# A change to a kernel

A Trainium2 kernel in raw Bass. Each change is traced through the code before it is run; then its result is given, and at the end why.

## The inputs

From the reference program:

~~~python
kernel_name = 'mk_xattn_ffn_d2_seqx_r4_2d2a1c'
~~~

The reference program's inputs, by name, type and shape:

~~~text
x: float32 [8, 256, 256]
ctx_1024: float32 [8, 256, 256]
L0_xattn_igate_w: float32 [8, 768]
L0_xattn_igate_b: float32 [8]
L0_xattn_fgate_w: float32 [8, 768]
L0_xattn_fgate_b: float32 [8]
L0_xattn_norm_w: float32 [256]
L0_ffn_Wg: float32 [256, 32]
L0_ffn_W1: float32 [32, 256, 128]
L0_ffn_W2: float32 [32, 128, 256]
L0_ffn_W3: float32 [32, 256, 128]
L0_ffn_Ws1: float32 [256, 256]
L0_ffn_Ws2: float32 [256, 256]
L0_ffn_Ws3: float32 [256, 256]
L1_xattn_pe: float32 [512, 64]
L1_xattn_W_in: float32 [256, 256]
L1_xattn_b_in: float32 [256]
L1_xattn_g_ln: float32 [256]
L1_xattn_beta_ln: float32 [256]
L1_xattn_Wp1: float32 [64, 320]
L1_xattn_bp1: float32 [320]
L1_xattn_Wp2: float32 [320, 256]
L1_xattn_bp2: float32 [256]
L1_xattn_a: float32 [1]
L1_xattn_g1: float32 [256]
L1_xattn_be1: float32 [256]
L1_xattn_W1a: float32 [256, 512]
L1_xattn_b1a: float32 [512]
L1_xattn_W1b: float32 [512, 256]
L1_xattn_b1b: float32 [256]
L1_xattn_g2: float32 [256]
L1_xattn_be2: float32 [256]
L1_xattn_W2a: float32 [256, 512]
L1_xattn_b2a: float32 [512]
L1_xattn_W2b: float32 [512, 256]
L1_xattn_b2b: float32 [256]
L1_ffn_w_router: float32 [256, 8]
L1_ffn_w_gating: float32 [256, 8]
L1_ffn_w_gate: float32 [8, 256, 1024]
L1_ffn_w_up: float32 [8, 256, 1024]
L1_ffn_w_down: float32 [8, 1024, 256]
~~~

## The kernel

This version passes the check below. Parts that the changes do not touch are left out, as marked.

~~~python
import concourse.bass as bass
from concourse import mybir
from contextlib import ExitStack
F32 = mybir.dt.float32
F32R = mybir.dt.float32r
BF16 = mybir.dt.bfloat16
U32 = mybir.dt.uint32
I32 = mybir.dt.int32
ALU = mybir.AluOpType
ACT = mybir.ActivationFunctionType
AXX = mybir.AxisListType.X
P = 128
B, SEQ, D = 8, 256, 256
NT = B * SEQ // P
# ... lines 15 to 19 left out
BLK = 512
UW = 3 * BLK
EPS = 1e-5
ARENA = 212800 // 64 * 64
U_FA, U_FB, U_L1 = 1, 3, 5
N_L1 = 32
TILES = B * SEQ * TOPK // P + E0
PAIRS = TILES // 2
EW = 3 * D
RING = 6
SLOT = (3, 4, 5, 0, 1, 2)
FAR = float(1 << 20)
# ... lines 32 to 39 stand in the diff
        base = (nc.sbuf_base + 63) // 64 * 64
        ctx.enter_context(nc.sbuf_tensor("arena", [P, ARENA], mybir.dt.uint8))
        top = [base]
        start, end = {}, {}
        def at(name, shape, dt=F32, off=None):
            n = 2 if dt == BF16 else 4
            for s in shape[1:]:
                n *= s
            n = (n + 63) // 64 * 64
            if off is None:
                off = top[0]
                top[0] += n
            start[name], end[name] = off, off + n
            return nc.alloc_sbuf_tensor_at(name, shape, dt, offset=off)
        x = at("x", [P, NT, D])
        dcw = at("dcw", [P, NT, D])
        ya = at("ya", [P, NT, D])
        xn = at("xn", [P, NT, D])
        xTH = at("xTH", [P, 2, NT * P], F32R)
        xTL = at("xTL", [P, 2, NT * P], F32R)
        wS = at("wS", [P, 2, UW])
        wH = at("wH", [P, 2, UW], F32R)
        wL = at("wL", [P, 2, UW], F32R)
        sg = at("sg", [P, 2, 512])
        hF = at("hF", [P, 2, 512])
        hH = at("hH", [P, 2, 512], F32R)
        hL = at("hL", [P, 2, 512], F32R)
        tF = at("tF", [P, 2, 512])
        ident = at("ident", [P, P])
        bcv = at("bcv", [P, 7, D])
        cols = at("cols", [P, 19])
        sc0 = at("sc0", [P, NT, E0])
        sc1 = at("sc1", [P, NT, E0])
        sc2 = at("sc2", [P, NT, E0])
        sc3 = at("sc3", [P, NT, E0])
        selm = at("selm", [P, NT, E0], BF16)
        cw2 = at("cw2", [P, NT, 16])
        st = at("st", [P, NT, 6])
        mv = at("mv", [P, NT, 2])
# ... lines 79 to 100 left out
        tri = at("tri", [P, 2, P], BF16)
# ... lines 102 to 122 left out
        eS = at("eS", [P, 3, EW])
# ... lines 124 to 130 left out
        Dm = at("Dm", [P, 2, 384], F32, end["cx"])
        Cm = at("Cm", [P, 3, 384], F32, end["Dm"])
        rg = at("rg", [P, 256], F32, start["sc0"])
        r1 = at("r1", [P, 256], F32, end["rg"])
        r2 = at("r2", [P, 256], F32, end["r1"])
        r3 = at("r3", [P, 256], F32, end["r2"])
        rF = at("rF", [P, 256], F32, end["r3"])
        rM = at("rM", [P, 256], F32, end["rF"])
        AE = at("AE", [P, 256], F32, end["rM"])
        ones = at("ones", [P, 256], F32, end["AE"])
# ... lines 141 to 146 stand in the diff
        xl = at("xl", [P, 4, 2, D], F32, start["ya"])
        yo = at("yo", [P, 4, 2, D], F32, end["xl"])
        rhH = at("rhH", [P, 2, 2, P], F32R, start["sg"])
        rhL = at("rhL", [P, 2, 2, P], F32R, end["rhH"])
        rs_ = at("rs_", [P, 2, 2, P], F32, start["hF"])
        rh = at("rh", [P, 2, 2, P], F32, end["rs_"])
        cmpt = at("cmpt", [1, TILES, E0], F32, start["dcw"])
        upf = at("upf", [1, PAIRS + 4], F32, end["cmpt"])
        downf = at("downf", [1, PAIRS + 4], F32, end["upf"])
        downw = at("downw", [1, PAIRS + 4], I32, end["downf"])
# ... lines 157 to 183 left out
        ps = ctx.enter_context(nc.psum_tensor("ps", [P, 8, 512], F32))
        def sem(name):
            return ctx.enter_context(nc.semaphore(name))
# ... lines 187 to 192 left out
        stage_loaded = [sem("stage0_loaded"), sem("stage1_loaded")]
# ... lines 194 to 197 left out
        dve_step = sem("dve_step")
# ... lines 199 to 243 left out
        xT_done = sem("xT_done")
        xT_copied = sem("xT_copied")
        xT_high = sem("xT_high")
        xT_low = sem("xT_low")
        gate_split = sem("gate_split")
        logitsT_done = sem("logitsT_done")
        logitsT_copied = sem("logitsT_copied")
        logits_done = sem("logits_done")
        shifted_done = sem("shifted_done")
        exp_done = sem("exp_done")
# ... lines 254 to 260 stand in the diff
        slots_done = sem("slots_done")
        table_done = sem("table_done")
        zero_done = sem("zero_done")
        zeros_stored = sem("zeros_stored")
# ... lines 265 to 275 left out
        tM_done = sem("tM_done")
        tHT_done = sem("tHT_done")
        tH_high = sem("tH_high")
        tH_low = sem("tH_low")
        tY_done = sem("tY_done")
        tile_done = sem("tile_done")
        gathered = [sem(f"gathered{i}") for i in range(4)]
        combined = sem("combined")
        w_high = sem("w_high")
        w_low = sem("w_low")
        up_done = sem("up_done")
        silu_done = sem("silu_done")
        mul_done = sem("mul_done")
        h_high = sem("h_high")
        shared_low = sem("shared_low")
        h_low = sem("h_low")
        down_done = sem("down_done")
        evac_done = sem("evac_done")
# ... lines 294 to 297 left out
        def wait_low(eng, value):
            if not isinstance(value, int) or value > U8:
                eng.wait_ge(h_low, value - U8)
            elif value > 0:
                eng.wait_ge(shared_low, value)
        def pairs_done(k):
            return 0 if isinstance(k, int) and k <= 0 else k * 2 + 1
        def f32(ap):
            return ap.bitcast(F32)
        def blocks(t, slot, plain):
            v = t[:, slot, :].rearrange("p (a c) -> p a c", c=BLK)
            return v[:, 0:3:2, :] if plain else v
        @block.sync
        def _(sp):
# ... lines 312 to 351 left out
        def _(dve):
            steps = [0]
            def link(ins):
                steps[0] += 1
                ins.then_inc(dve_step, 1)
                dve.wait_ge(dve_step, steps[0])
            lns = [0]
            def layernorm(src, dst, counted=False, between=None):
# ... lines 360 to 381 left out
            def statistics(src, g):
                for n in range(4 * g, 4 * g + 4):
                    last = dve.bn_stats(st[:, n, :], src[:, n, :])
                link(last)
            def layernorm_group(src, dst, g, signal):
                tiles = range(4 * g, 4 * g + 4)
                rstd_group(src, g)
                for n in tiles:
                    last = dve.tensor_scalar(dst[:, n, :], src[:, n, :], mv[:, n, 0:1], rs[:, n:n + 1], ALU.subtract, ALU.mult)
                    if signal:
                        last.then_inc(norm_done, 1)
                if not signal:
                    link(last)
# ... lines 395 to 494 left out
            def high_parts(r, groups=range(4)):
                for j in range(2 * groups[0], 2 * groups[-1] + 2):
                    g, c = j // 2, j % 2
                    dve.wait_ge(xT_copied, 8 * r + j + 1)
                    dve.tensor_copy(xTH[:, c, g * 512:(g + 1) * 512], tF[:, j % 2, :]).then_inc(xT_high, 1)
            def step(n, b, muls):
                if muls is not None:
                    wait_low(dve, n - 1)
                    dve.wait_ge(silu_done, n + 1)
                    dve.tensor_tensor(hF[:, b, :], sg[:, b, :], ps[:, 2 + b, :], ALU.mult).then_inc(mul_done, 1)
                    dve.wait_ge(mul_done, n + 1 - muls)
                else:
                    dve.wait_ge(silu_done, n + 1)
                wait(dve, down_done, n - 1)
                dve.tensor_copy(hH[:, b, :], hF[:, b, :]).then_inc(h_high, 1)
            def evacuate(m, n, g, pair, dst, scale):
                dve.wait_ge(down_done, n + 1)
                wait(dve, evac_done, m * 4)
                for t in range(4):
                    tile = 4 * g + t
                    acc = ps[:, 4 + 2 * pair + t // 2, (t % 2) * 256:(t % 2) * 256 + 256]
                    if scale is None:
                        last = dve.tensor_tensor(dst[:, tile, :], acc, dst[:, tile, :], ALU.add)
                    else:
                        last = dve.scalar_tensor_tensor(dst[:, tile, :], acc, scale(tile), dst[:, tile, :], ALU.mult, ALU.add)
                    last.then_inc(evac_done, 1)
# ... lines 521 to 630 left out
            def tile_low(q, b):
                dve.wait_ge(tT_high, q + 1)
                wait(dve, tU_done, q - 1)
                dve.tensor_tensor(hL[:, b, :], ps[:, b, :], f32(hH[:, b, :]), ALU.subtract).then_inc(tT_low, 1)
            def tile_mul(q, b):
                dve.wait_ge(tS_done, q + 1)
                wait(dve, tHT_done, q - 1)
                dve.tensor_tensor(rh[:, b, :, :], rs_[:, b, :, :], ps[:, 2 + b, :].rearrange("p (t c) -> p t c", t=2)[:, :, P:],
                                  ALU.mult).then_inc(tM_done, 1)
            def hidden_low(q, b):
                dve.wait_ge(tH_high, q + 1)
                wait(dve, tile_done, pairs_done(q - 1))
                dve.tensor_tensor(rhL[:, b, :, :], ps[:, 4 + b, 0:D].rearrange("p (t c) -> p t c", t=2), f32(rhH[:, b, :, :]),
                                  ALU.subtract).then_inc(tH_low, 1)
            def tile_out(q, b, ring, stored):
                dve.wait_ge(tile_done, pairs_done(q + 1))
                if stored is not None:
                    dve.wait_ge(tile_stored[ring], stored)
                dve.tensor_copy(yo[:, ring, :, :], ps[:, 6 + b, :].rearrange("p (t d) -> p t d", t=2)).then_inc(tY_done, 1)
# ... lines 650 to 652 left out
            def body(it, first=False, last=False):
                for j in range(4):
# ... lines 655 to 660 left out
                    if not (first and j == 0):
                        ring = (j + 3) % 4
                        filled = it if j else it - 1
                        tile_out(q - 1, (j + 1) % 2, ring, None if first or (isinstance(filled, int) and filled < 1) else filled * 16)
            body(0, first=True)
            body(1)
            with dve.Fori(2, PAIRS // 4 - 1) as it:
# ... lines 668 to 714 stand in the diff
            dve.wait_ge(logits_done, 2)
            link(dve.tensor_reduce(sm[:, :, :], l1, AXX, ALU.max))
            link(dve.tensor_tensor(s1, l1, smb, ALU.subtract))
            dve.tensor_scalar(s1[:, :, 1, :], s1[:, :, 1, :], 10.0, None, ALU.mult).then_inc(shifted_done, 1)
            dve.wait_ge(exp_done, 2)
            link(dve.tensor_reduce(sm[:, :, :], s1, AXX, ALU.add))
            link(dve.reciprocal(sm[:, :, :], sm[:, :, :]))
            link(dve.tensor_tensor(s1, s1, smb, ALU.mult))
            link(dve.tensor_tensor(sc1[:, :, 0:8], s1[:, :, 0, :], s1[:, :, 1, :], ALU.mult))
# ... lines 724 to 730 left out
            def expert_step(it, local):
                n, b = it * 16 + (8 * U_L1 + local), local % 2
                wait_low(dve, n - 1)
                dve.wait_ge(silu_done, n + 1)
                dve.tensor_tensor(hF[:, b, :], sg[:, b, :], ps[:, 2 + b, :], ALU.mult).then_inc(mul_done, 1)
                dve.wait_ge(mul_done, n + 1 - PLAIN)
                wait(dve, down_done, n - 1)
# ... lines 738 to 744 stand in the diff
                dve.wait_ge(down_done, it * 16 + (8 * U_L1 + 2 * pair + 2))
                wait(dve, evac_done, m * 4 - 12)
                for t in (2 * half, 2 * half + 1):
                    tile = pair % 4 * 4 + t
                    acc = ps[:, 4 + 2 * (pair % 2) + t // 2, (t % 2) * D:(t % 2) * D + D]
                    dve.scalar_tensor_tensor(x[:, tile, :], acc, cw2[:, tile, bass.ds(it, 1)], x[:, tile, :],
                                             ALU.mult, ALU.add).then_inc(evac_done, 1)
# ... lines 752 to 765 left out
        def _(act):
            lns = [0]
            def deviation():
                lns[0] += 1
                act.wait_ge(var_done, lns[0])
                act.activation(sd[:, :], ve[:, :], ACT.Sqrt).then_inc(std_done, 1)
            def deviation_group(g):
                lns[0] += 1
                act.wait_ge(var_done, lns[0])
                act.activation(sd[:, 4 * g:4 * g + 4], ve[:, 4 * g:4 * g + 4], ACT.Sqrt).then_inc(std_done, 1)
            def mix_copy(j, dst):
                act.wait_ge(mixT_done, j + 1)
                act.activation(dst, ps[:, j % 4, :], ACT.Identity).then_inc(mixT_copied, 1)
# ... lines 779 to 809 left out
            act.wait_ge(head_var, B)
            act.activation(rstd[:, :, :, :], var[:, :, :, :], ACT.Ln).then_inc(head_rstd, 1)
            act.wait_ge(head_rstd, 1)
            act.activation(rstd[:, :, :, :], rstd[:, :, :, :], ACT.Exp, scale=-0.5).then_inc(head_rstd, 1)
            act.activation(ea[:, :], alog[:, :], ACT.Exp).then_inc(window_done, 1)
            act.wait_ge(window_done, 1)
            act.activation(wnd[:, :], nl[:, :], ACT.Exp, scale=ea[:, :]).then_inc(window_done, 1)
# ... lines 817 to 822 left out
            act.activation(ea[:, :], alog[:, :], ACT.Copy).then_inc(window_done, 1)
            act.wait_ge(filtF_done, 1)
            act.activation(WF[0:FT, :, :].rearrange("p e d -> p (e d)"), ps[0:FT, 0:4, :].rearrange("p a c -> p (a c)"),
                           ACT.Copy).then_inc(filtF_copied, 1)
            for g in range(4):
                deviation_group(g)
            def transposed(r, gain=None, offset=None, groups=range(4)):
                for j in range(2 * groups[0], 2 * groups[-1] + 2):
                    c = j % 2
                    act.wait_ge(xT_done, 8 * r + j + 1)
                    wait(act, xT_high, 8 * r + j - 1)
                    wait(act, xT_low, 8 * r + j - 1)
                    if gain is None:
                        last = act.activation(tF[:, c, :], ps[:, j % 4, :], ACT.Identity)
                    else:
                        last = act.activation(tF[:, c, :], ps[:, j % 4, :], ACT.Identity,
                                              scale=cols[:, gain + c:gain + c + 1], bias=cols[:, offset + c:offset + c + 1])
                    last.then_inc(xT_copied, 1)
            def copy_logits(q, width):
                for g in range(4):
                    act.wait_ge(logitsT_done, 4 * q + g + 1)
# ... lines 844 to 851 stand in the diff
                wait(act, mul_done, n - 1 - muls)
                act.wait_ge(up_done, n + 1)
                act.activation(sg[:, b, :], ps[:, b, :], ACT.Silu).then_inc(silu_done, 1)
            deviation()
# ... lines 856 to 859 left out
            act.wait_ge(stage_loaded[0], 16)
            act.activation(sH[:, :], sS[:, :], ACT.Copy).then_inc(w_high, 1)
            for i in range(8):
                silu(i, i % 2, 0)
            def inverse_copy(q):
                for h in range(2):
                    act.wait_ge(inv_done, 2 * (q + 1))
                    act.activation(dcw[:, 4 * q + h:4 * q + 4:2, :], ps[:, 4 + 2 * (q % 2) + h, :].rearrange("p (b d) -> p b d", b=2),
                                   ACT.Copy).then_inc(inv_copied, 1)
            def spectrum_copy(n):
                act.wait_ge(zF_done, n + 1)
                wait(act, prod_dve, n - 1)
                act.activation(Zs[0:FT, n % 2, :, :], ps[0:FT, 0:4, :], ACT.Copy).then_inc(zF_copied, 1)
            act.wait_ge(table_done, 1)
            act.wait_ge(qk_done, B * NH)
            spectrum_copy(0)
            act.wait_ge(shared_low, 8)
            act.wait_ge(down_done, 8)
            act.activation(WG[0:FT, :, :], WF[0:FT, :, :], ACT.Copy).then_inc(filter_moved, 1)
# ... lines 879 to 895 left out
            def tile_high(q, b):
                act.wait_ge(tT_done, q + 1)
                wait(act, tU_done, q - 1)
                act.activation(hH[:, b, :], ps[:, b, :], ACT.Copy).then_inc(tT_high, 1)
            def tile_silu(q, b):
                act.wait_ge(tU_done, q + 1)
                wait(act, tM_done, q - 1)
                act.activation(rs_[:, b, :, :], ps[:, 2 + b, :].rearrange("p (t c) -> p t c", t=2)[:, :, 0:P], ACT.Silu).then_inc(tS_done, 1)
            def hidden_high(q, b):
                act.wait_ge(tHT_done, q + 1)
                wait(act, tile_done, pairs_done(q - 1))
                act.activation(rhH[:, b, :, :], ps[:, 4 + b, 0:D].rearrange("p (t c) -> p t c", t=2), ACT.Copy).then_inc(tH_high, 1)
            act.wait_ge(scattered, 64 * 16)
            act.wait_ge(evac_done, 4 * M_FA)
# ... lines 910 to 927 left out
                        store_pair(q - 2, (j + 2) % 4)
            body(0, first=True)
            with act.Fori(1, PAIRS // 4 - 1) as it:
                body(it)
# ... lines 932 to 957 stand in the diff
            act.activation(s1, s1, ACT.Exp).then_inc(exp_done, 1)
            def experts(it, last):
                for local in range(16):
                    silu(it * 16 + (8 * U_L1 + local), local % 2, PLAIN)
                    if local == 2:
                        split_high(it * 2 + (U_L1 + 1), 0, it * 16 + 16 * (U_L1 // 2 + 2))
                    if local == 10 and not last:
                        split_high(it * 2 + (U_L1 + 2), 1, it * 16 + 16 * (U_L1 // 2 + 2))
# ... lines 966 to 969 left out
        def _(pool):
            steps = [0]
            def link(ins):
                steps[0] += 1
                ins.then_inc(pool_step, 1)
                pool.wait_ge(pool_step, steps[0])
# ... lines 976 to 985 left out
            pool.tensor_tensor(id2[:, :], ident[:, 0:64], ident[:, 64:128], ALU.add).then_inc(id2_done, 1)
# ... lines 987 to 1014 left out
            def low_parts(r, groups=range(4)):
                for j in range(2 * groups[0], 2 * groups[-1] + 2):
                    g, c = j // 2, j % 2
                    pool.wait_ge(xT_high, 8 * r + j + 1)
                    pool.tensor_tensor(xTL[:, c, g * 512:(g + 1) * 512], tF[:, j % 2, :],
                                       f32(xTH[:, c, g * 512:(g + 1) * 512]), ALU.subtract).then_inc(xT_low, 1)
            def add_bias(r, which, g):
                pool.wait_ge(norm_done, NT * (r + 1) + 4 * g + 4)
                t = ya[:, 4 * g:4 * g + 4, :]
                pool.tensor_tensor(t, t, bcv[:, which:which + 1, :].to_broadcast([P, 4, D]), ALU.add).then_inc(bias_added, 1)
            def split_low(u, slot, plain=False):
                pool.wait_ge(w_high, u + 1)
                pool.tensor_tensor(blocks(wL, slot, plain), blocks(wS, slot, plain), f32(blocks(wH, slot, plain)),
                                   ALU.subtract).then_inc(w_low, 1)
            def low(n, b):
                pool.wait_ge(h_high, n + 1)
                pool.tensor_tensor(hL[:, b, :], hF[:, b, :], f32(hH[:, b, :]), ALU.subtract).then_inc(h_low, 1)
            def split_expert(e):
                high, low_ = eHL[:, SLOT[e % RING], 0, :], eHL[:, SLOT[e % RING], 1, :]
                if e >= RING:
                    pool.wait_ge(tile_done, pool.value_load(ptab[0:1, e - RING:e - RING + 1], min_val=1, max_val=TILES + 1))
                pool.wait_ge(estage_loaded[e % 3], e // 3 * 16 + 16)
                pool.tensor_tensor(high, eS[:, e % 3, :], zcol[:, :].to_broadcast([P, EW]), ALU.add).then_inc(ew_high, 1)
                pool.wait_ge(ew_high, e + 1)
                pool.tensor_tensor(low_, eS[:, e % 3, :], f32(high), ALU.subtract).then_inc(ew_ready, 1)
            low_parts(0)
            pool.wait_ge(w_high, 1)
            pool.tensor_tensor(sL[:, :], sS[:, :], f32(sH[:, :]), ALU.subtract).then_inc(w_low, 1)
            pool.wait_ge(zeros_stored, 16 * (TILES * D // UW))
            def scatter(count):
                for _ in range(count):
# ... lines 1046 to 1048 left out
                    pool.indirect_dma_start(xs_d, bass.IndirectOffsetOnAxis(ap=idS[:, n, k:k + 1], axis=0), xn[:, n, :], None,
                                            bounds_check=TILES * P - 1, oob_is_err=False).then_inc(scattered, 16)
# ... lines 1051 to 1054 left out
            pool.wait_ge(evac_done, 4 * M_FA)
            for e in range(E0):
                if e == 3:
                    pool.wait_ge(prod_dve, 8)
                    pool.wait_ge(zF_done, 8)
                split_expert(e)
# ... lines 1061 to 1087 stand in the diff
                    split_low(it * 2 + (U_L1 + 2), 1)
            with pool.Fori(0, N_L1 // 2 - 1) as it:
                experts(it, False)
            experts(N_L1 // 2 - 1, True)
        @block.tensor
        def _(pe):
            pe.wait_ge(const_loaded, 13 * 16)
            pe.wait_ge(ctx_loaded, 16)
            for j in range(16):
                src, g, c = (cx, xn)[j // 8], j % 8 // 2, j % 2
# ... lines 1098 to 1117 left out
            def scores(i):
# ... lines 1119 to 1129 left out
                pe.matmul(ps[:, 2 + i % 2, 256:384], sel[:, i, :], MHL[:, P:SEQ], start=False, stop=True,
                          skip_group_check=True).then_inc(arg_done, 1)
# ... lines 1132 to 1177 left out
            def transposes(r):
                for j in range(8):
                    g, c = j // 2, j % 2
                    if j >= 4:
                        pe.wait_ge(xT_copied, 8 * r + j - 3)
                    pe.wait_ge(norm_done, NT * (r + 1) + 4 * g + 4)
                    for t in range(4):
                        last = pe.transpose(ps[:, j % 4, t * P:(t + 1) * P], xn[:, 4 * g + t, c * P:(c + 1) * P], ident[:, :])
                    last.then_inc(xT_done, 1)
# ... lines 1187 to 1204 left out
            def up(n, local, u, slot, muls):
                g, c, b = local % 8 // 2, local % 2, local % 2
                if local % 8 == 0:
                    pe.wait_ge(w_low, u + 1)
                wait(pe, silu_done, n - 1)
                if muls is not None:
                    wait(pe, mul_done, n - 1 - muls)
                for half in range(2 if muls is not None else 1):
                    q = 0
                    for k in range(2):
                        col = half * BLK + k * D + c * P
                        for w, s, v in ((wH, sH, xTH), (wL, sL, xTH), (wH, sH, xTL)):
                            last = pe.matmul(ps[:, 2 * half + b, :], piece(w, s, slot, col, P), v[:, k, g * 512:(g + 1) * 512],
                                             start=q == 0, stop=q == 5)
                            q += 1
                last.then_inc(up_done, 1)
            def down(n, local, m, slot, pair, opens, closes):
                c, b = local % 2, local % 2
                wait_low(pe, n + 1)
                if opens:
                    wait(pe, evac_done, (m - 1) * 4)
                for t in range(4):
                    o = ps[:, 4 + 2 * pair + t // 2, (t % 2) * D:(t % 2 + 1) * D]
                    col = 2 * BLK + c * D
                    for q, (h, w, s) in enumerate(((hH, wH, sH), (hL, wH, sH), (hH, wL, sL))):
                        last = pe.matmul(o, h[:, b, t * P:(t + 1) * P], piece(w, s, slot, col, D),
                                         start=(opens and t % 2 == 0 and q == 0), stop=(closes and q == 2), skip_group_check=True)
                last.then_inc(down_done, 1)
# ... lines 1233 to 1301 left out
            def hidden_transpose(q, b):
                pe.wait_ge(tM_done, q + 1)
                wait(pe, tH_low, q - 1)
# ... lines 1305 to 1307 left out
            def tile_down(q, b, v):
                offs = [place(v >> 10), place(v >> 15)]
                pe.wait_ge(tH_low, q + 1)
                wait(pe, tY_done, q - 1)
                for t in range(2):
# ... lines 1313 to 1316 left out
                    last.then_inc(tile_done, 1)
# ... lines 1318 to 1322 left out
            pe.sem_inc(tile_done, 1)
# ... lines 1324 to 1327 left out
            for it in range(PAIRS // 4):
                v = ahead
                for j in range(4):
                    q = 4 * it + j
                    if q + 2 < PAIRS:
                        tile_transpose(q + 2, j % 2, (j + 2) % 4, (q + 2) // 4 * 16 + 16)
                    if q + 1 < PAIRS:
                        tile_up(q + 1, (j + 1) % 2, v[j])
                    if j == 2 and it + 2 <= PAIRS // 4:
                        ahead = load_words(it + 2)
                    hidden_transpose(q, j % 2)
# ... lines 1339 to 1359 stand in the diff
            def expert_down(it, local):
                down(it * 16 + (8 * U_L1 + local), local, it * 8 + (M_L1 + local // 2), 1 - local // 8, local // 2 % 2,
                     local % 2 == 0, local % 2 == 1)
            def experts(it, last):
# ... lines 1364 to 1375 left out
def constants(np):
# ... lines 1377 to 1382 left out
    pos = np.arange(2 * P)
# ... lines 1384 to 1392 left out
    tri = np.stack([(t < s) * 1.0, np.ones((P, P))], 1)
    nl = -np.stack([2 * p, 2 * (p + P), 2 * p + 1, 2 * (p + P) + 1], 1)
    f = np.float32
    return {"ident": np.eye(P).astype(f), "fz": forward(p).astype(f), "fw": fw.astype(f), "gi": gfull.astype(f),
            "maskT": mask, "tri": tri, "nl": nl.astype(f), "iot": np.tile(np.arange(E0), (P, 1)).astype(f),
            "tilen": np.tile(np.arange(TILES), (P, 1)).astype(f)}
def kernel(**inputs):
# ... lines 1400 to 1404 left out
    I = {k: np.asarray(v) for k, v in inputs.items()}
# ... lines 1406 to 1409 left out
    A = constants(np)
# ... lines 1411 to 1415 left out
    A["gbias"] = np.concatenate([np.tile(I["L0_xattn_igate_b"], B), np.tile(I["L0_xattn_fgate_b"], B)]).reshape(P, 1)
# ... lines 1417 to 1442 left out
    A = {k: np.ascontiguousarray(v) for k, v in A.items()}
# ... lines 1444 to 1448 left out
~~~

## The check

Each version is built for the chip and then run in the instruction-level simulator with its race detector on. The run must end, and the outputs must be finite and agree with the reference within bounds. A version can fail by a data race, a semaphore race, a deadlock, NaN or inf, wrong values, a read of memory that it has not written, or a refusal by the build. The simulator fills memory that was never written with NaN and refuses most reads of bytes that still belong to an earlier tile.

## Change 1, to the kernel above

~~~diff
--- before.py
+++ after.py
@@ -32,8 +32,10 @@
 U8 = 8
 PLAIN = 32
 M_FA = 4
-M_FB = M_FA + 8
-M_L1 = M_FB + 8
+M_L1 = M_FA + 8
+FIRST = 8
+BLOCKS = (("A", 0), ("A", 1), ("B", 0), ("A", 2), ("B", 1), ("A", 3), ("B", 2), ("B", 3))
+TURNS = (("A", 0), ("A", 1), ("B", 0), ("A", 2), ("B", 1), ("L", 0), ("A", 3), ("B", 2), ("L", 1), ("B", 3), ("L", 2), ("L", 3))
 def build(nc, dram, out_d):
     ctx = ExitStack()
     with ctx:
@@ -141,6 +143,25 @@
         MHL = at("MHL", [P, 256], F32R, end["ones"])
         id2 = at("id2", [P, 64], F32, end["MHL"])
         hC = at("hC", [P, B, 512], F32, start["xn"])
+        xnA = at("xnA", [P, 4, D], F32, start["xn"])
+        xnB = at("xnB", [P, 4, D], F32, end["xnA"])
+        xnL = at("xnL", [P, 4, D], F32, end["xnB"])
+        fH = at("fH", [P, 2, 2, BLK], F32R, start["eS"])
+        fL0 = at("fL0", [P, 2, BLK], F32R, end["xnL"])
+        fL1 = at("fL1", [P, 2, BLK], F32R, start["sg"])
+        bT = at("bT", [P, 2, D], F32R, start["bcv"])
+        oT = at("oT", [P, P], F32R, start["tri"])
+        bf = at("bf", [P, 2, D], F32R, start["sc1"])
+        bh = at("bh", [P, 2, D], F32, start["sc3"])
+        v8 = at("v8", [P, 8], F32, start["sc2"])
+        h8 = at("h8", [P, 8], F32, end["v8"])
+        y8 = at("y8", [P, 8], F32, end["h8"])
+        u8 = at("u8", [P, 8], F32, end["y8"])
+        scA = at("scA", [P, NT], F32, end["u8"])
+        ofA = at("ofA", [P, NT], F32, end["scA"])
+        scN = at("scN", [P, 3, NT], F32, end["ofA"])
+        ofN = at("ofN", [P, 3, NT], F32, end["scN"])
+        assert end["fH"] <= end["eS"] and end["fL0"] <= end["xn"] and end["ofN"] <= end["sc2"] and end["oT"] <= end["tri"]
         eHL = at("eHL", [P, RING, 2, EW], F32R, start["wS"])
         assert end["eHL"] <= end["wL"]
         eFlat = eHL[:, :, :, :].rearrange("p r a c -> p (r a c)")
@@ -254,7 +275,11 @@
         chosen_done = sem("chosen_done")
         counts_done = sem("counts_done")
         cw_done = sem("cw_done")
-        bias_added = sem("bias_added")
+        bias_ready = sem("bias_ready")
+        scaled = {k: sem("scaled" + k) for k in "ABL"}
+        normed = {k: sem("normed" + k) for k in "ABL"}
+        block_added = sem("block_added")
+        residual_added = sem("residual_added")
         xs_d = nc.dram_tensor("slots_in", (TILES * P, D), F32, kind="Internal").ap()
         ys_d = nc.dram_tensor("slots_out", (TILES * P, D), F32, kind="Internal").ap()
         counts_read = sem("counts_read")
@@ -668,47 +693,123 @@
                 body(it)
             body(PAIRS // 4 - 1, last=True)
             tile_out(PAIRS - 1, 1, 3, (PAIRS // 4 - 1) * 16)
-            for n in range(NT):
+            def turn(kind, g):
+                return TURNS.index((kind, g))
+            def combine(n):
                 dve.wait_ge(gathered[n % 4], 64 * (n // 4 + 1))
                 for k in range(TOPK):
                     last = dve.scalar_tensor_tensor(x[:, n, :], yg[:, n % 4, k, :], wk[:, n, k:k + 1], x[:, n, :], ALU.mult, ALU.add)
                     if k < TOPK - 1:
                         link(last)
                 last.then_inc(combined, 1)
-                if n % 4 == 1 and n > 4:
-                    high_parts(1, [n // 4 - 1])
-                if n % 4 == 3:
-                    g = n // 4
-                    dve.wait_ge(combined, n + 1)
-                    layernorm_group(x, ya, g, False)
-                    layernorm_group(ya, xn, g, True)
-            high_parts(1, [3])
-            def dense(u0, m0, biases, after):
-                for i in range(16):
-                    step(8 * u0 + i, i % 2, None)
-                    if i % 2 == 0 and i:
-                        g = i // 2 - 1
-                        if g < 4:
-                            dve.wait_ge(bias_added, biases + g + 1)
-                        evacuate(m0 + g, 8 * u0 + i - 1, g % 4, g % 2, ya, None)
-                    if i > 10 and i % 2:
-                        after(i // 2 - 5)
-                evacuate(m0 + 7, 8 * u0 + 15, 3, 1, ya, None)
-                after(3)
-            def times_filtered(g):
-                t = ya[:, 4 * g:4 * g + 4, :]
-                dve.wait_ge(evac_done, 4 * (M_FB - 3 + g))
-                link(dve.tensor_tensor(t, t, dcw[:, 4 * g:4 * g + 4, :], ALU.mult))
-                statistics(ya, g)
-            def add_residual(g):
-                t = x[:, 4 * g:4 * g + 4, :]
-                dve.wait_ge(evac_done, 4 * (M_L1 - 3 + g))
-                link(dve.tensor_tensor(t, t, ya[:, 4 * g:4 * g + 4, :], ALU.add))
-                statistics(x, g)
-            dense(U_FA, M_FA, 0, times_filtered)
-            layernorm(ya, xn, counted=True, between=2)
-            dense(U_FB, M_FB, 4, add_residual)
-            layernorm(x, xn, counted=True, between=3)
+            def inverse_root(w):
+                v, h, y, u = v8[:, 0:w], h8[:, 0:w], y8[:, 0:w], u8[:, 0:w]
+                link(dve.tensor_scalar(h.bitcast(I32), v.bitcast(I32), 1, None, ALU.logical_shift_right))
+                link(dve.tensor_scalar(y.bitcast(I32), h.bitcast(I32), -1.0, 1597463007.0, ALU.mult, ALU.add))
+                for _ in range(3):
+                    link(dve.tensor_tensor(u, y, y, ALU.mult))
+                    link(dve.scalar_tensor_tensor(u, u, -0.5, v, ALU.mult, ALU.mult))
+                    link(dve.scalar_tensor_tensor(y, u, 1.5, y, ALU.add, ALU.mult))
+            def scales(kind, src, g):
+                r = slice(4 * g, 4 * g + 4)
+                j = "ABL".index(kind)
+                statistics(src, g)
+                for n in range(4 * g, 4 * g + 4):
+                    last = dve.bn_aggr(mv[:, n, :], st[:, n, :])
+                link(last)
+                link(dve.tensor_scalar(v8[:, 0:4], mv[:, r, 1], EPS, None, ALU.add))
+                if kind == "A":
+                    link(dve.reciprocal(u8[:, 0:4], v8[:, 0:4]))
+                    link(dve.tensor_tensor(u8[:, 0:4], u8[:, 0:4], mv[:, r, 1], ALU.mult))
+                    link(dve.tensor_scalar(v8[:, 4:8], u8[:, 0:4], EPS, None, ALU.add))
+                    inverse_root(8)
+                    dve.tensor_copy(scA[:, r], y8[:, 0:4])
+                    dve.tensor_tensor(scN[:, j, r], y8[:, 0:4], y8[:, 4:8], ALU.mult)
+                    link(dve.scalar_tensor_tensor(ofA[:, r], mv[:, r, 0], -1.0, y8[:, 0:4], ALU.mult, ALU.mult))
+                    dve.tensor_tensor(ofN[:, j, r], ofA[:, r], y8[:, 4:8], ALU.mult).then_inc(scaled[kind], 1)
+                else:
+                    inverse_root(4)
+                    dve.tensor_copy(scN[:, j, r], y8[:, 0:4])
+                    dve.scalar_tensor_tensor(ofN[:, j, r], mv[:, r, 0], -1.0, y8[:, 0:4], ALU.mult, ALU.mult).then_inc(scaled[kind], 1)
+                dve.wait_ge(scaled[kind], g + 1)
+            def turned_low(kind, g):
+                for c in range(2):
+                    dve.wait_ge(xT_copied, 8 + 2 * turn(kind, g) + c + 1)
+                    src = ps[:, 2 + c, :] if kind == "L" else tF[:, c, :]
+                    dve.tensor_tensor(xTL[:, c, g * 512:(g + 1) * 512], src, f32(xTH[:, c, g * 512:(g + 1) * 512]),
+                                      ALU.subtract).then_inc(xT_low, 1)
+            def ffn_low(kind, g, c):
+                n = FIRST + 4 * BLOCKS.index((kind, g)) + c
+                dve.wait_ge(silu_done, n + 1)
+                dve.tensor_tensor(hL[:, n % 2, :], hF[:, n % 2, :], f32(hH[:, n % 2, :]), ALU.subtract).then_inc(h_low, 1)
+            def block_out(kind, g):
+                pos = BLOCKS.index((kind, g))
+                dst = ya if kind == "A" else x
+                dve.wait_ge(down_done, FIRST + 4 * pos + 4)
+                if kind == "A":
+                    dve.wait_ge(normed["A"], 4 * g + 4)
+                else:
+                    dve.wait_ge(residual_added, g + 1)
+                for t in range(4):
+                    acc = ps[:, 4 + 2 * (pos % 2) + t // 2, (t % 2) * D:(t % 2 + 1) * D]
+                    dve.tensor_tensor(dst[:, 4 * g + t, :], acc, dst[:, 4 * g + t, :], ALU.add).then_inc(evac_done, 1)
+                dve.wait_ge(evac_done, 4 * (M_FA + pos + 1))
+                if kind == "A":
+                    t = ya[:, 4 * g:4 * g + 4, :]
+                    dve.tensor_tensor(t, t, dcw[:, 4 * g:4 * g + 4, :], ALU.mult).then_inc(block_added, 1)
+                    dve.wait_ge(block_added, g + 1)
+                    scales("B", ya, g)
+                else:
+                    scales("L", x, g)
+            link(dve.tensor_copy(bf[:, :, :], bcv[:, 0:2, :]))
+            link(dve.tensor_tensor(bh[:, :, :], bcv[:, 0:2, :], f32(bf[:, :, :]), ALU.subtract))
+            link(dve.tensor_scalar(bh[:, :, :], bh[:, :, :], ident[:, 1:2], None, ALU.mult))
+            link(dve.scalar_tensor_tensor(bT[:, :, :], f32(bf[:, :, :]), ident[:, 0:1], bh[:, :, :], ALU.mult, ALU.add))
+            dve.tensor_tensor(oT[:, :], ident[:, 0:1].to_broadcast([P, P]), ident[:, 1:2].to_broadcast([P, P]), ALU.add).then_inc(bias_ready, 1)
+            dve.wait_ge(bias_ready, 1)
+            for n in range(4):
+                combine(n)
+            dve.wait_ge(combined, 4)
+            scales("A", x, 0)
+            turned_low("A", 0)
+            for g in range(4):
+                later = [4 * g + 4 + t for t in range(4)] if g < 3 else []
+                if later:
+                    combine(later[0])
+                ffn_low("A", g, 0)
+                ffn_low("A", g, 1)
+                if g >= 1:
+                    turned_low("B", g - 1)
+                if later:
+                    combine(later[1])
+                ffn_low("A", g, 2)
+                if g >= 2:
+                    turned_low("L", g - 2)
+                ffn_low("A", g, 3)
+                if g >= 1:
+                    ffn_low("B", g - 1, 0)
+                block_out("A", g)
+                if g >= 1:
+                    ffn_low("B", g - 1, 1)
+                    ffn_low("B", g - 1, 2)
+                if later:
+                    combine(later[2])
+                if g >= 1:
+                    ffn_low("B", g - 1, 3)
+                if later:
+                    combine(later[3])
+                    dve.wait_ge(combined, 4 * g + 8)
+                    scales("A", x, g + 1)
+                if g >= 1:
+                    block_out("B", g - 1)
+                if later:
+                    turned_low("A", g + 1)
+            turned_low("B", 3)
+            turned_low("L", 2)
+            for c in range(4):
+                ffn_low("B", 3, c)
+            block_out("B", 3)
+            turned_low("L", 3)
             l1 = ps[:, 4, 0:NT * 16].rearrange("p (n a e) -> p n a e", n=NT, a=2)
             s1 = sc0[:, :, 0:16].rearrange("p n (a e) -> p n a e", a=2)
             smb = sm[:, :, :].unsqueeze(3).to_broadcast([P, NT, 2, E1])
@@ -738,7 +839,7 @@
                 dve.tensor_copy(hH[:, b, :], hF[:, b, :]).then_inc(h_high, 1)
             def expert_low(it, local):
                 n, b = it * 16 + (8 * U_L1 + local), local % 2
-                dve.wait_ge(h_high, n + 1)
+                dve.wait_ge(h_high, n + 1 - PLAIN)
                 dve.tensor_tensor(hL[:, b, :], hF[:, b, :], f32(hH[:, b, :]), ALU.subtract).then_inc(h_low, 1)
             def mixed(it, pair, half):
                 m = it * 8 + (M_L1 + pair)
@@ -844,8 +945,6 @@
                     act.activation(lgT[0:width, g * 512:(g + 1) * 512], ps[0:width, 4 + g, :], ACT.Copy).then_inc(logitsT_copied, 1)
             def split_high(u, slot, loaded, plain=False):
                 act.wait_ge(stage_loaded[slot], loaded)
-                if isinstance(u, int) and u in (1, 2):
-                    act.wait_ge(tile_done, TILES + 1)
                 wait(act, down_done, (u - 1) * 8)
                 act.activation(blocks(wH, slot, plain), blocks(wS, slot, plain), ACT.Copy).then_inc(w_high, 1)
             def silu(n, b, muls):
@@ -932,26 +1031,78 @@
             body(PAIRS // 4 - 1, last=True)
             store_pair(PAIRS - 2, 2)
             store_pair(PAIRS - 1, 3)
-            split_high(1, 1, 16, plain=True)
-            def dense(u0, bias):
-                for i in range(16):
-                    n, b, u = 8 * u0 + i, i % 2, u0 + i // 8
-                    c = 2 * (i // 8) + i % 2
-                    act.wait_ge(up_done, n + 1)
-                    wait_low(act, n - 1)
-                    act.activation(hF[:, b, :], ps[:, b, :], ACT.Silu, bias=cols[:, bias + c:bias + c + 1]).then_inc(silu_done, 1)
-                    if i % 8 == 1:
-                        split_high(u + 1, (u + 1) % 2, 16 * ((u + 1) // 2 + 1), plain=u + 1 < U_L1)
+            def normalise(kind, g):
+                src, dst = {"A": (x, xnA), "B": (ya, xnB), "L": (x, xnL)}[kind]
+                j = "ABL".index(kind)
+                act.wait_ge(scaled[kind], g + 1)
+                if g:
+                    act.wait_ge(xT_done, 8 + 2 * TURNS.index((kind, g - 1)) + 2)
+                for t in range(4):
+                    n = 4 * g + t
+                    if kind == "A":
+                        act.activation(ya[:, n, :], x[:, n, :], ACT.Identity, scale=scA[:, n:n + 1], bias=ofA[:, n:n + 1])
+                    act.activation(dst[:, t, :], src[:, n, :], ACT.Identity, scale=scN[:, j, n:n + 1],
+                                   bias=ofN[:, j, n:n + 1]).then_inc(normed[kind], 1)
+            def turned(kind, g):
+                i = TURNS.index((kind, g))
+                older = [q for q in range(i) if TURNS[q][0] != "L"]
+                for c in range(2):
+                    act.wait_ge(xT_done, 8 + 2 * i + c + 1)
+                    high = xTH[:, c, g * 512:(g + 1) * 512]
+                    if kind == "L":
+                        act.activation(high, ps[:, 2 + c, :], ACT.Identity).then_inc(xT_copied, 1)
+                    else:
+                        gain, offset = (0, 2) if kind == "A" else (4, 6)
+                        scale, bias = cols[:, gain + c:gain + c + 1], cols[:, offset + c:offset + c + 1]
+                        act.wait_ge(xT_low, 8 + 2 * older[-1] + c + 1 if older else 8)
+                        act.activation(tF[:, c, :], ps[:, 2 + c, :], ACT.Identity, scale=scale, bias=bias)
+                        act.activation(high, ps[:, 2 + c, :], ACT.Identity, scale=scale, bias=bias).then_inc(xT_copied, 1)
+            def ffn_silu(kind, g, c):
+                n = FIRST + 4 * BLOCKS.index((kind, g)) + c
+                col = (8 if kind == "A" else 12) + c
+                act.wait_ge(up_done, n + 1)
+                wait_low(act, n - 1)
+                act.activation(hF[:, n % 2, :], ps[:, n % 2, :], ACT.Silu, bias=cols[:, col:col + 1])
+                act.wait_ge(down_done, n - 1)
+                act.activation(hH[:, n % 2, :], ps[:, n % 2, :], ACT.Silu, bias=cols[:, col:col + 1]).then_inc(silu_done, 1)
+            for i in range(2):
+                act.wait_ge(stage_loaded[1 - i], 16 + 16 * i)
+                act.activation(blocks(wH, 1 - i, True), blocks(wS, 1 - i, True), ACT.Copy).then_inc(w_high, 1)
+            for i in range(2):
+                act.wait_ge(stage_loaded[1 - i], 32 + 16 * i)
+                act.activation(fH[:, i, :, :], blocks(wS, 1 - i, True), ACT.Copy).then_inc(w_high, 1)
+            normalise("A", 0)
+            turned("A", 0)
             for g in range(4):
-                deviation_group(g)
-                deviation_group(g)
-                transposed(1, 0, 2, [g])
-            dense(U_FA, 8)
-            deviation()
-            transposed(2, 4, 6)
-            dense(U_FB, 12)
-            deviation()
-            transposed(3)
+                ffn_silu("A", g, 0)
+                ffn_silu("A", g, 1)
+                if g >= 1:
+                    turned("B", g - 1)
+                ffn_silu("A", g, 2)
+                if g >= 2:
+                    turned("L", g - 2)
+                ffn_silu("A", g, 3)
+                if g >= 1:
+                    ffn_silu("B", g - 1, 0)
+                    ffn_silu("B", g - 1, 1)
+                normalise("B", g)
+                if g >= 1:
+                    ffn_silu("B", g - 1, 2)
+                    ffn_silu("B", g - 1, 3)
+                if g < 3:
+                    normalise("A", g + 1)
+                if g >= 1:
+                    normalise("L", g - 1)
+                if g < 3:
+                    turned("A", g + 1)
+            turned("B", 3)
+            turned("L", 2)
+            for c in range(4):
+                ffn_silu("B", 3, c)
+                if c == 1:
+                    split_high(U_L1, 1, 16 * (U_L1 // 2 + 1))
+            normalise("L", 3)
+            turned("L", 3)
             copy_logits(1, 16)
             act.wait_ge(shifted_done, 2)
             s1 = sc0[:, :, 0:16]
@@ -1061,27 +1212,34 @@
             pool.wait_ge(slots_done, TOPK + 1)
             for i in range(4):
                 pool.wait_ge(tile_stored[i], PAIRS // 4 * 16)
-            for n in range(NT):
+            def gather(n):
                 wait(pool, combined, n - 3)
                 for k in range(TOPK):
                     pool.indirect_dma_start(yg[:, n % 4, k, :], None, ys_d, bass.IndirectOffsetOnAxis(ap=idG[:, n, k:k + 1], axis=0),
                                             bounds_check=TILES * P - 1, oob_is_err=False).then_inc(gathered[n % 4], 16)
-                if n % 4 == 3 and n > 3:
-                    low_parts(1, [n // 4 - 1])
-            low_parts(1, [3])
+            def add_residual(g):
+                pool.wait_ge(block_added, g + 1)
+                t = x[:, 4 * g:4 * g + 4, :]
+                pool.tensor_tensor(t, t, ya[:, 4 * g:4 * g + 4, :], ALU.add).then_inc(residual_added, 1)
+            def second_low(i):
+                pool.wait_ge(w_high, 4 + i)
+                pool.tensor_tensor((fL0, fL1)[i][:, :, :], blocks(wS, 1 - i, True), f32(fH[:, i, :, :]), ALU.subtract).then_inc(w_low, 1)
+            for n in range(4):
+                gather(n)
             split_low(1, 1, True)
-            def dense(u0, r):
-                for i in range(16):
-                    low(8 * u0 + i, i % 2)
-                    if i < 8 and i % 2 == 0:
-                        add_bias(r, r - 1, i // 2)
-                    if i % 8 == 1:
-                        u = u0 + i // 8 + 1
-                        split_low(u, u % 2, u < U_L1)
-            dense(U_FA, 1)
-            low_parts(2)
-            dense(U_FB, 2)
-            low_parts(3)
+            split_low(2, 0, True)
+            for n in range(4, 8):
+                gather(n)
+            for i in range(2):
+                second_low(i)
+            for g in range(4):
+                if g:
+                    add_residual(g - 1)
+                if g < 2:
+                    for n in range(4 * g + 8, 4 * g + 12):
+                        gather(n)
+            add_residual(3)
+            split_low(U_L1, 1)
             def experts(it, last):
                 split_low(it * 2 + (U_L1 + 1), 0)
                 if not last:
@@ -1339,21 +1497,95 @@
                     if q:
                         tile_down(q - 1, (j + 1) % 2, v[j])
             tile_down(PAIRS - 1, 1, wrap)
-            def dense(u0, m0, r):
-                pe.wait_ge(xT_copied, 8 * (r + 1))
-                for i in range(17):
-                    if i < 8 and i % 2 == 0:
-                        pe.wait_ge(xT_low, 8 * r + i + 2)
-                    if i < 16:
-                        up(8 * u0 + i, i, u0 + i // 8, (u0 + i // 8) % 2, None)
-                    if i:
-                        j = i - 1
-                        down(8 * u0 + j, j, m0 + j // 2, (u0 + j // 8) % 2, j // 2 % 2, j % 2 == 0, j % 2 == 1)
-            transposes(1)
-            dense(U_FA, M_FA, 1)
-            transposes(2)
-            dense(U_FB, M_FB, 2)
-            transposes(3)
+            def turn(kind, g):
+                i = TURNS.index((kind, g))
+                src = {"A": xnA, "B": xnB, "L": xnL}[kind]
+                pe.wait_ge(normed[kind], 4 * g + 4)
+                for c in range(2):
+                    pe.wait_ge(xT_copied, 8 + 2 * (i - 1) + c + 1 if i else 8)
+                    if i and TURNS[i - 1][0] == "L":
+                        pe.wait_ge(xT_low, 8 + 2 * (i - 1) + c + 1)
+                    for t in range(4):
+                        last = pe.transpose(ps[:, 2 + c, t * P:(t + 1) * P], src[:, t, c * P:(c + 1) * P], ident[:, :])
+                    last.then_inc(xT_done, 1)
+            def ffn_up(kind, g, c):
+                n = FIRST + 4 * BLOCKS.index((kind, g)) + c
+                if c == 0:
+                    pe.wait_ge(xT_low, 8 + 2 * TURNS.index((kind, g)) + 2)
+                    pe.wait_ge(w_low, 3 if kind == "A" else 5)
+                pe.wait_ge(silu_done, n - 1)
+                q = 0
+                for k in range(2):
+                    col = k * D + c % 2 * P
+                    if kind == "A":
+                        high, low = wH[:, 1 - c // 2, col:col + P], wL[:, 1 - c // 2, col:col + P]
+                    else:
+                        high, low = fH[:, c // 2, 0, col:col + P], (fL0, fL1)[c // 2][:, 0, col:col + P]
+                    for w, v in ((high, xTH), (low, xTH), (high, xTL)):
+                        last = pe.matmul(ps[:, n % 2, :], w, v[:, k, g * 512:(g + 1) * 512], start=q == 0, stop=q == 5)
+                        q += 1
+                last.then_inc(up_done, 1)
+            def ffn_down(kind, g, c):
+                pos = BLOCKS.index((kind, g))
+                n = FIRST + 4 * pos + c
+                wait_low(pe, n + 1)
+                if c == 0:
+                    pe.wait_ge(evac_done, 4 * (M_FA + pos - 1))
+                    pe.wait_ge(bias_ready, 1)
+                col = c % 2 * D
+                if kind == "A":
+                    high, low = (w[:, 1 - c // 2, 2 * BLK + col:2 * BLK + col + D] for w in (wH, wL))
+                else:
+                    high, low = fH[:, c // 2, 1, col:col + D], (fL0, fL1)[c // 2][:, 1, col:col + D]
+                for t in range(4):
+                    o = ps[:, 4 + 2 * (pos % 2) + t // 2, (t % 2) * D:(t % 2 + 1) * D]
+                    if c == 0:
+                        pe.matmul(o, oT[:, :], bT[:, "AB".index(kind), :], start=t % 2 == 0, stop=False, skip_group_check=True)
+                    for q, (h, w) in enumerate(((hH, high), (hL, high), (hH, low))):
+                        last = pe.matmul(o, h[:, n % 2, t * P:(t + 1) * P], w, start=False, stop=(c == 3 and q == 2),
+                                         skip_group_check=True)
+                last.then_inc(down_done, 1)
+            pe.wait_ge(tM_done, PAIRS)
+            pe.wait_ge(tH_low, PAIRS)
+            pe.wait_ge(tY_done, PAIRS)
+            turn("A", 0)
+            for g in range(4):
+                ffn_up("A", g, 0)
+                ffn_up("A", g, 1)
+                if g >= 1:
+                    turn("B", g - 1)
+                ffn_up("A", g, 2)
+                ffn_down("A", g, 0)
+                if g >= 2:
+                    turn("L", g - 2)
+                ffn_up("A", g, 3)
+                ffn_down("A", g, 1)
+                if g >= 1:
+                    ffn_up("B", g - 1, 0)
+                ffn_down("A", g, 2)
+                if g >= 1:
+                    ffn_up("B", g - 1, 1)
+                ffn_down("A", g, 3)
+                if g >= 1:
+                    ffn_up("B", g - 1, 2)
+                    ffn_down("B", g - 1, 0)
+                    ffn_up("B", g - 1, 3)
+                    for c in range(1, 4):
+                        ffn_down("B", g - 1, c)
+                if g < 3:
+                    turn("A", g + 1)
+            turn("B", 3)
+            turn("L", 2)
+            ffn_up("B", 3, 0)
+            ffn_up("B", 3, 1)
+            ffn_up("B", 3, 2)
+            ffn_down("B", 3, 0)
+            ffn_up("B", 3, 3)
+            for c in range(1, 4):
+                ffn_down("B", 3, c)
+            turn("L", 3)
+            pe.wait_ge(evac_done, 4 * M_L1)
+            pe.wait_ge(xT_low, 32)
             logits(3, 1, wg1H, wg1L, 16)
             def expert_up(it, local):
                 up(it * 16 + (8 * U_L1 + local), local, it * 2 + (U_L1 + local // 8), 1 - local // 8, PLAIN)
~~~

### Trace

1. Hunks in order.
- Constants: `M_FB` goes, `M_L1` becomes 12; `FIRST`, `BLOCKS`, `TURNS` are new.
- Allocations: aliases over xn, eS, sg, bcv, tri, sc1, sc2, sc3.
- Semaphores: `bias_added` is replaced by `bias_ready`, `scaled`, `normed`, `block_added`, `residual_added`.
- Vector: the combine and both dense layers become one interleaved schedule with a bit-trick inverse root; `expert_low` waits `n + 1 - PLAIN`.
- Scalar: the `tile_done` wait goes from `split_high`; new normalise, turned and silu with its own hH.
- Pool: gathers spread out, `second_low`, `add_residual`.
- Tensor: turns on banks 2 and 3, ups on 0 and 1, downs on 4 to 7, bias by matmul.

2. Space. xn holds 16*256*4 = 16384 bytes; xnA, xnB, xnL take 12288 and fL0 4096, an exact fit. fH is 8192 inside eS's 9216. fL1 is 4096, as is sg. oT is 512, as is tri. The small tensors in sc2 take 256+64+64+192+192 = 768, which the assertion checks. bf and bh take 2048 each; whether they spill past sc1 and sc3 depends on E0, whose line is left out, and so are the placements of yg and wk. No printed line puts live data there.

3. Bias. bf is the rounded bias and bh the rest, kept on partition 1 by `ident[:, 1:2]`; bT has high on partition 0 and low on partition 1, zeros elsewhere. oT has ones in rows 0 and 1. The product is high+low. bT overwrites bcv rows 0:2 only after bf and bh are linked. PE waits `bias_ready`. Operands are F32R, written under F32R names.

4. Accumulation bits. At c==0, t=0 the bias matmul starts the bank and clears its bits; t=1 has start False, and its columns have clear bits, so it overwrites (the Trainium skill's PSUM page states this rule). t=2 starts the next bank. Every later product adds. No other group opens in these banks before evacuation.

5. Inverse root. v>>1, then magic minus h in fp32: h near 2^29 loses low bits only, leaving a seed good to a few percent. Three Newton steps, `u=-0.5*y*y*v`, `y=(u+1.5)*y`, bring it to fp32 level. For A, v8[4:8] = v/(v+eps)+eps is the variance of the first norm's output plus eps, and scN is the product of both roots, ofN the scaled offset. All intermediate reads are linked. The unlinked scA and scN writes precede the signalled ofN on the in-order engine.

6. Counts of n. Positions 0..7 give n = 8..39. Ups, silus, lows and downs go A0, A1, B0, A2, B1, A3, B2, B3 on all engines, so counts are monotone. Experts start at 40. h_high gets 32 fewer increments, matching `- PLAIN`. Evacuations end at 16+32 = 48 = 4*M_L1. xT counts end at 8+24 = 32, matching `pe.wait_ge(xT_low, 32)`.

7. Turns. Vector, Scalar and Tensor all run A0; A1; B0, A2; B1, L0, A3; B2, L1; B3, L2; L3, equal to TURNS. Can tF be overwritten early? `older[-1]` names the last non-L turn, and its xT_low is awaited. Can PE overwrite bank 2+c while DVE reads it for L? The next turn waits xT_low for that c; after A or B, only Scalar reads PSUM, closed by xT_copied.

8. Hidden buffers. For n=10 Scalar waits up_done 11 and h_low 1 (low of n=8) before writing hF slot 0, then down_done 9 before hH. PE runs up 10, then down 8, so nothing circles. For n=18: h_low 9, down_done 17; PE issues up 18 on silu_done 17, then down 16 after low 16, which Vector issues before `block_out("A", 1)`. n=11 needs down 9, issued after up 11, which needs only silu 9. For n=38: silu_done 37 releases the up, then down 36.

9. Middle trip g=1 over all engines. Scalar holds at `normalise("B", 1)` for scaled B 2; Vector reaches it after down_done 16, and PE's down 15 comes after up 17, needing silu_done 16. That is met. Vector then lows 17, 18, 19, combines 10, 11, scales A2 and does block_out B0, which waits residual_added 1. Pool reaches add_residual(0) after gather 11, which needs combined 8, reached in trip 0. Scalar's normalise L0 precedes turned A2. No cycle.

10. Gathers. gather(15) needs combined 12, reached in g=1; combine 12..15 run in g=2. `gathered[n%4]` is refilled only after combined n-3, so one filling is in flight per semaphore.

11. Weights. w_high goes 2,3,4,5,6 and w_low the same. Pool's split_low(1), split_low(2) need no combine, so Scalar's waits on stage_loaded 32 and 48 can be met provided the loads wait on w_low; those sync lines are left out and unchanged. fH over eS is written after that load, thus after the expert splits. A's up waits w_low 3, B's 5. `split_high(U_L1, 1, 48)` waits down_done 32 = all blocks through A3, the last reader of wH slot 1. Pool's wL follows w_high 6.

12. The removed `tile_done` wait. wH lies in eHL, which PE reads in the tile phase. Scalar first issues store_pair(PAIRS-1), whose body is left out but which must follow the last tY_done; `tile_out` waits tile_done TILES+1. Pool has tile_stored. For PE, tM_done, tH_low, tY_done cover banks 2 to 7, and tile_up's wait on lows covers 0 and 1.

13. Residual. Pool writes x[g] after block_added; Scalar's reads of x[g] are done since block_out waited normed A. ya[g] is only read afterwards. Vector adds to x after residual_added. The arithmetic gives the old sum: ya times dcw, then x+ya+ffn.

14. Expert entry. Logits write banks 4 to 7 after evac 48; the ups at 40 and 41 write banks 2 and 3 after xT_low 32; sg over fL1 is written after up_done 41, which follows all B3 downs in PE order. Closed.

15. Weighing: no fault is found in the printed lines. The riskiest new access is Scalar's write to wH and fH without `tile_done`, closed by the tY_done chain and the stage loads. The rest of the doubt lies in unseen aliases such as yg, wk and E0. The forecast is that the version passes.

Verdict before the run: it passes the check (chance of passing: 77 in 100).

### Result

The version passed the check. It also gave the right result on a Trainium2 chip.

## Why change 1 passed

A near version failed with a data race:

~~~text
RaceCondition: Single-core race (core 0)
WRITE(fH_141) without proper synchronization with prior op READ(fH_141) which is DVE instruction #791, but this WRITE is only synchronized with DVE instructions through #787.
[cut]
~~~

From that version to this one:

~~~diff
--- before.py
+++ after.py
@@ -152,4 +152,5 @@
         bT = at("bT", [P, 2, D], F32R, start["bcv"])
         oT = at("oT", [P, P], F32R, start["tri"])
+        bf = at("bf", [P, 2, D], F32R, start["sc1"])
         bh = at("bh", [P, 2, D], F32, start["sc3"])
         v8 = at("v8", [P, 8], F32, start["sc2"])
@@ -761,9 +762,8 @@
                 else:
                     scales("L", x, g)
-            link(dve.tensor_copy(fH[:, 0, 0, :], bcv[:, 0:2, :].rearrange("p a d -> p (a d)")))
-            link(dve.tensor_tensor(bh[:, :, :], bcv[:, 0:2, :], f32(fH[:, 0, 0, :]).rearrange("p (a d) -> p a d", a=2), ALU.subtract))
+            link(dve.tensor_copy(bf[:, :, :], bcv[:, 0:2, :]))
+            link(dve.tensor_tensor(bh[:, :, :], bcv[:, 0:2, :], f32(bf[:, :, :]), ALU.subtract))
             link(dve.tensor_scalar(bh[:, :, :], bh[:, :, :], ident[:, 1:2], None, ALU.mult))
-            link(dve.scalar_tensor_tensor(bT[:, :, :], f32(fH[:, 0, 0, :]).rearrange("p (a d) -> p a d", a=2), ident[:, 0:1], bh[:, :, :],
-                                          ALU.mult, ALU.add))
+            link(dve.scalar_tensor_tensor(bT[:, :, :], f32(bf[:, :, :]), ident[:, 0:1], bh[:, :, :], ALU.mult, ALU.add))
             dve.tensor_tensor(oT[:, :], ident[:, 0:1].to_broadcast([P, P]), ident[:, 1:2].to_broadcast([P, P]), ALU.add).then_inc(bias_ready, 1)
             dve.wait_ge(bias_ready, 1)
~~~

The bias split is the easiest place to break. Vector rounds the biases into `bf`, reads it for `bh`, and reads it again for `bT`. `bf` starts at `start["sc1"]`. Between those reads no printed line of another engine writes it, each of the four steps is linked, and PE waits for `bias_ready` before using `bT` and `oT`.

The near version used `fH[:, 0, 0, :]` as that scratch. Scalar fills the same bytes with `act.activation(fH[:, i, :, :], blocks(wS, 1 - i, True), ACT.Copy)`. Ahead of that write it waits for `stage_loaded[1 - i]`, and nothing printed there waits for the bias steps. The message names a write of fH ordered with Vector only through #787, while the read is #791. Outside Vector, this Scalar copy is the only printed write to `fH`, so it is the writer; #791 is likely one of the two later reads of the scratch, in the `bh` or `bT` step. Waits that Scalar had already passed cover older Vector work only.

The deciding rule comes from the skill's overview and the message: engines run their own streams, so before another engine writes a reused buffer it needs a wait that proves the last read complete, directly or through other engines. A separate `bf` removes the shared bytes, so Scalar needs no such wait. The passing version ran right on the chip; no chip run of the near version is shown.

The trace in hindsight. Step 3 came nearest: it followed bf, bh and bT through their links and the `bias_ready` wait. Whether anything else uses the scratch bytes got one line, in step 2, that no printed line puts live data there. Step 15 named Scalar's writes to wH and fH without `tile_done` as the main risk, and did not set the bias scratch against them. Steps 6 to 8 recount correctly: n from 8 to 39, evacuations 48, xT counts 32. Step 12 rested on the left-out `store_pair` body, step 11 on left-out load lines, and step 2 left E0, yg and wk open. The pass settles these doubts for this version.

To carry over. When a change borrows part of a buffer as scratch before its real filling, check that the engine doing the filling waits for the last scratch read; a wait on the load that feeds it does not cover a compute instruction's read unless the load was itself issued behind a wait or an explicit drain that covers that read.
